# A change to a kernel

A Trainium2 kernel in raw Bass. Each change is traced through the code before it is run; then its result is given, and at the end why.

## The inputs

From the reference program:

~~~python
kernel_name = 'mk_prb_d1_jaxref_r8_e9d5bd'
_drawn_inputs = setup_inputs
def setup_inputs(seed: int=0):
    np.random.seed(seed)
    _w = jnp.asarray
    def _L0_attn_setup():
        import jax, jax.numpy as jnp
        import numpy as np
        EMB, KDIM, B, S = (128, 64, 8, 256)
        key = jax.random.key(seed)
        kx, kq, kk, kv1, kv2 = jax.random.split(key, 5)
        def xavier(k, shape):
            fan_in, fan_out = shape
            lim = (6.0 / (fan_in + fan_out)) ** 0.5
            return jax.random.uniform(k, shape, jnp.float32, -lim, lim)
        return {'x': jax.random.normal(kx, (B, S, EMB), jnp.float32), 'w_q': xavier(kq, (EMB, KDIM)), 'w_k': xavier(kk, (EMB, KDIM)), 'w_v1': xavier(kv1, (EMB, KDIM)), 'w_v2': xavier(kv2, (KDIM, EMB))}
    _L0_attn_in = _L0_attn_setup()
    def _L0_ffn_setup():
        import jax, jax.numpy as jnp
        import numpy as np
        E = 16
        H = 128
        F = 256
        TOP_K = 1
        B, S = (2, 128)
        key = jax.random.key(seed)
        ks = jax.random.split(key, 7)
        s = 0.02
        return {'hidden_states': jax.random.normal(ks[0], (B, S, H), jnp.float32), 'w_router': jax.random.normal(ks[1], (E, H), jnp.float32) * s, 'gate_up_proj': jax.random.normal(ks[2], (E, H, 2 * F), jnp.float32) * s, 'down_proj': jax.random.normal(ks[3], (E, F, H), jnp.float32) * s, 'w_gate': jax.random.normal(ks[4], (F, H), jnp.float32) * s, 'w_up': jax.random.normal(ks[5], (F, H), jnp.float32) * s, 'w_down': jax.random.normal(ks[6], (H, F), jnp.float32) * s}
    _L0_ffn_in = _L0_ffn_setup()
    _d = {'L0_attn_x': _L0_attn_in['x'], 'L0_attn_w_q': _L0_attn_in['w_q'], 'L0_attn_w_k': _L0_attn_in['w_k'], 'L0_attn_w_v1': _L0_attn_in['w_v1'], 'L0_attn_w_v2': _L0_attn_in['w_v2'], 'L0_ffn_w_router': _L0_ffn_in['w_router'], 'L0_ffn_gate_up_proj': _L0_ffn_in['gate_up_proj'], 'L0_ffn_down_proj': _L0_ffn_in['down_proj'], 'L0_ffn_w_gate': _L0_ffn_in['w_gate'], 'L0_ffn_w_up': _L0_ffn_in['w_up'], 'L0_ffn_w_down': _L0_ffn_in['w_down']}
    _x0 = _d['L0_attn_x']
    _d['L0_attn_x'] = jax.random.normal(jax.random.fold_in(jax.random.key(seed), 1), (4, 1024, 128), dtype=_x0.dtype)
    del _x0
    return _d
def setup_inputs(seed=0):
    import zlib
    import numpy as np
    out = dict(_drawn_inputs(seed))
    spreads = {}
    factors = {'L0_ffn_w_router': 8.0,
     'L0_ffn_gate_up_proj': 8.0,
     'L0_ffn_down_proj': 8.0,
     'L0_ffn_w_gate': 6.961,
     'L0_ffn_w_up': 6.905,
     'L0_ffn_w_down': 6.879}
    for name, (base, spread) in spreads.items():
        noise = np.random.default_rng([zlib.crc32(name.encode()), seed]).standard_normal(out[name].shape)
        drawn = base * np.exp(spread * noise) if base else spread * noise
        out[name] = jnp.asarray(drawn.astype(out[name].dtype))
    for name, factor in factors.items():
        out[name] = (out[name] * factor).astype(out[name].dtype)
    return out
~~~

## The kernel

This version passes the check below. Parts that the changes do not touch are left out, as marked.

~~~python
from contextlib import ExitStack
import numpy as np
import concourse.bass as bass
import concourse.mybir as mybir
from concourse.alu_op_type import AluOpType as ALU
ACT = mybir.ActivationFunctionType
AX = mybir.AxisListType
F32 = mybir.dt.float32
F32R = mybir.dt.float32r
BF16 = mybir.dt.bfloat16
I32 = mybir.dt.int32
U32 = mybir.dt.uint32
U16 = mybir.dt.uint16
P = 128
GT = 4
GC = GT * P
# ... lines 17 to 19 left out
def build(nc, x, w_small, w_gate_up, w_down, scratch, y_rows, out):
    B, S, EMB = x.shape
    NT = B * S // P
    NG = NT // GT
    BT = S // P
    BG = BT // GT
    NE, FE = w_down.shape[1], w_down.shape[2]
# ... lines 27 to 30 left out
    ID, SCORE, ROW = P, P + 1, P + 2
    VR = P + NE
    EB = NE // B
    assert NP % 6 == 0 and NE == 1 << CODE and EMB == P and BG == 2 and FC == 2 and w_gate_up.shape[2] == GC
# ... lines 35 to 41 left out
    STEPS = GT + 2 * GT
    with ExitStack() as ctx:
# ... lines 44 to 66 left out
        weh = sb("weh", [P, NE, 2 * FE], F32R)
        we_raw = nc.alloc_sbuf_tensor_at("we_raw", [P, NE, 2 * FE], F32, offset=top[0])
        wel = sb("wel", [P, NE, 2 * FE], F32R)
        wed = sb("wed", [P, NE, FE])
        identf = sb("identf", [P, P])
        identb = sb("identb", [P, P], BF16)
        causal = sb("causal", [P, P], BF16)
        before = sb("before", [P, P], BF16)
# ... lines 75 to 77 left out
        starts_b = sb("starts_b", [P, NE], BF16)
        lastf = sb("lastf", [P, NE])
        same_expert = sb("same_expert", [P, NE, NT], BF16)
        ones_e = sb("ones_e", [P, NE])
        slot_first = sb("slot_first", [1, NS])
        stats = sb("stats", [P, BT, 6])
        total, mean, diff, sq, m2, both, var, rstd = [sb(f"ln{i}", [P, BT]) for i in range(8)]
# ... lines 85 to 87 left out
        onehot = sb("onehot", [P, NE, NT], BF16)
        upto_tile = sb("upto_tile", [P, NE, NT], BF16)
# ... lines 90 to 94 left out
        slot_score = sb("slot_score", [P, NY, 2])
        blank = nc.alloc_sbuf_tensor_at("blank", [P, ROW], F32, offset=top[0])
        xe0 = sb("xe0", [P, 2, ROW])
        (rt_slots, rt_small), rt_end = overlay(top[0], [("rt_slots", [P, NT], F32), ("rt_small", [P, 3, NE], F32)])
        xe = [xe0, sb("xe1", [P, 2, ROW])]
# ... lines 100 to 104 left out
        negmax, den, rden = sb("negmax", [P, BT]), sb("den", [P, BT]), sb("rden", [P, BT])
# ... lines 106 to 110 left out
        a, a_end = overlay(top[0], [(f"xth{n}", [P, GC], F32R) for n in range(XB)]
# ... lines 112 to 114 left out
                           + [("hot_eq", [P, BT, NE], F32), ("hot_sel", [P, BT, NE], F32),
                              ("hot_first", [P, BT], F32), ("xt", [P, GC], F32)])
        xth, xtl, sg, h = a[:XB], a[XB:2 * XB], a[2 * XB:2 * XB + FC], a[2 * XB + FC:2 * XB + 2 * FC]
        hot_eq, hot_sel, hot_first, xt = a[2 * XB + 2 * FC:]
        h_last = [nc.alloc_sbuf_tensor_at(f"h_last{c}", [P, GC], F32, offset=at)
                  for c, at in enumerate((xth_at + (NG - 3) % XB * size([P, GC], F32),
                                          xth_at + (XB + (NG - 3) % XB) * size([P, GC], F32)))]
        c, c_end = overlay(att_start, [(f"prob{i}", [P, (i + 1) * P], F32) for i in PROB_ORDER]
                           + [(f"pt{n}", [P, GC], F32) for n in range(2)])
        prob, pt = [c[PROB_ORDER.index(i)] for i in range(BT)], c[BT:]
        (rt_over,), b_end = overlay(c_end, [("rt_over", [1, NS, NE], F32)])
        d, d_end = overlay(rows_start, [(f"xeh{q}", [P, 2, P], F32R) for q in range(2)]
                           + [(f"xel{q}", [P, 2, P], F32R) for q in range(2)]
# ... lines 128 to 130 left out
        xeh, xel, esg, eh, eht = [d[2 * n:2 * n + 2] for n in range(5)]
# ... lines 132 to 136 left out
        big = [psum(f"big{n}", 2 * GC) for n in range(2)]
        mid = [psum(f"mid{n}", GC) for n in range(2)]
# ... lines 139 to 151 left out
        xn_ready, xt_done = sem("xn_ready", 2), sem("xt_done", 2)
# ... lines 153 to 163 left out
        slots_ready, experts_ready = sem("slots_ready"), sem("experts_ready")
# ... lines 165 to 167 left out
        s_done, max_ready, exp_done = sem("s_done"), sem("max_ready"), sem("exp_done")
        pt_done, pt_ready, pv_done = sem("pt_done"), sem("pt_ready"), sem("pv_done")
        rden_ready, att_added, out_written = sem("rden_ready"), sem("att_added", 2), sem("out_written")
        xe_loaded, ids_kept, scores_kept = sem("xe_loaded", 2), sem("ids_kept"), sem("scores_kept")
        xet_done, xeh_ready, xel_ready = sem("xet_done"), sem("xeh_ready"), sem("xel_ready")
        egu_done, esg_ready, eh_ready = sem("egu_done"), sem("esg_ready"), sem("eh_ready")
# ... lines 174 to 176 left out
        primed = [ffn_done, *xt_done, *h_ready, *shared_added, *vr_kept, *qk_kept, s_done, k_lo_ready,
                  pv_done, pt_done, rden_ready, exp_done, pt_ready, *att_added]
# ... lines 179 to 182 left out
        def score_block(i):
            at = (i % 2) * GC if i < GT else 0
            return big[i // 2 if i < GT else i % 2], at
        def flat(ap):
            return ap.rearrange("p a b -> p (a b)")
# ... lines 188 to 200 left out
        def phase_d(eng, step, drain, between=None):
            for p in range(10):
                step(p, p % 2, (p - 2) // NY)
                if between:
                    between(p)
# ... lines 206 to 208 left out
            for p in range(NP - 2, NP + 2):
                step(p, p % 2, (p - 2) // NY)
                drain(p)
# ... lines 212 to 217 stand in the diff
        def _(sp):
            def load_x(b):
                sp.dma_start(res[:, b * BT:(b + 1) * BT, :], x_tiles[:, b * BT:(b + 1) * BT, :]
# ... lines 221 to 263 left out
            def load_rows(first_slot, q):
                sp.dma_start(xe[q][:, :, :],
                             scratch[bass.ds(first_slot, 2 * P), :].rearrange("(v p) r -> p v r", p=P)
                             ).then_inc(xe_loaded[q], 16)
            for p in range(4):
                if p >= 2:
                    sp.wait_ge(xet_done, p - 1)
                    sp.wait_ge(ids_kept, p - 1)
                    sp.wait_ge(scores_kept, p - 1)
                load_rows(p * 2 * P, p % 2)
            with sp.Fori(2, NP // 2) as i:
                first_slot = [sp.snap((2 * i + q) * 2 * P) for q in range(2)]
                used = [sp.snap(2 * i + q - 1) for q in range(2)]
                for q in range(2):
                    sp.wait_ge(xet_done, used[q])
                    sp.wait_ge(ids_kept, used[q])
                    sp.wait_ge(scores_kept, used[q])
# ... lines 281 to 290 left out
            for g in range(BG):
                sp.wait_ge(att_added[g], FIRST + B)
                store((B - 1) * BT + g * GT)
# ... lines 294 to 296 left out
        def _(pool):
            for s in primed:
                pool.sem_inc(s, FIRST)
            pool.memset(identf[:, :], 0.0).then_inc(const_step, 1)
            pool.memset(minus_half[:, :], -0.5).then_inc(const_made, 1)
            pool.wait_ge(const_step, 1)
            pool.affine_select(out=identf[:, :], in_=identf[:, :], compare_op=ALU.not_equal, fill=1.0, base=0,
# ... lines 304 to 322 left out
            pool.memset(blank[:, ID:SCORE].bitcast(I32), NO_TOKEN).then_inc(blanked, 1)
            pool.memset(blank[:, SCORE:ROW], 0.0).then_inc(blanked, 1)
# ... lines 325 to 336 left out
            pool.iota(lastf[:, :], pattern=[[-1, NE]], base=NE, channel_multiplier=0,
# ... lines 338 to 342 left out
            def weights_lo(e, part=0, parts=1):
                cols = slice(part * 2 * FE // parts, (part + 1) * 2 * FE // parts)
                pool.wait_ge(weh_ready, e + 1)
                last = pool.tensor_tensor(flat(wel[:, e:e + 1, cols]), flat(we_raw[:, e:e + 1, cols]),
# ... lines 347 to 363 stand in the diff
                pool.indirect_dma_start(scratch, bass.IndirectOffsetOnAxis(ap=slot[:, t:t + 1], axis=0),
                                        rows[:, t, :], None).then_inc(row_sent[t % FLY], 16)
                weights_lo(IN_STAGE + t // PARTS, t % PARTS, PARTS)
            for p in range(NP):
                pool.wait_ge(ids_kept, p + 1)
                pool.wait_ge(y_ready, p + 1)
                for t in range(2 * p, 2 * p + used(p)):
# ... lines 371 to 373 left out
            for g in RETURN_ORDER:
# ... lines 375 to 377 left out
                pool.tensor_tensor(flat(res[:, t, :]), flat(res[:, t, :]), flat(expert_out[:, t, :]), ALU.add
                                   ).then_inc(y_summed, 1)
        @block.vector
        def _(dve):
            mean_e, m2_e, mean_o, m2_o = (stats[:, :, i] for i in (1, 2, 4, 5))
            def ln_tiles(b, u):
                if u is None:
                    return slice(0, BT), b * (BT + 6) + 6
                return slice(u * GT, (u + 1) * GT), u * (GT + 6)
            def statistics(b, tiles):
                if not (isinstance(b, int) and b == 0):
                    dve.wait_ge(rstd_ready, 2 * b)
                for t in tiles:
                    dve.bn_stats(stats[:, t, :], flat(res[:, bass.ds(b * BT + t, 1), :])
                                 ).then_inc(ln_step, 1)
            def statistics_2(b, u=None):
                t, n0 = ln_tiles(b, u)
                dve.wait_ge(ln_step, n0 + (BT if u is None else GT))
# ... lines 396 to 398 left out
            def statistics_3(b, u=None):
                t, n0 = ln_tiles(b, u)
                dve.wait_ge(ln_step, n0 + (BT if u is None else GT) + 3)
                if u is None:
                    dve.wait_ge(xn_ready[1], b * GT)
                dve.tensor_scalar(mean[:, t], total[:, t], 0.5, None, ALU.mult).then_inc(ln_step, 1)
                dve.tensor_tensor(sq[:, t], diff[:, t], diff[:, t], ALU.mult).then_inc(ln_step, 1)
            def statistics_4(b, u=None):
                t, n0 = ln_tiles(b, u)
                dve.wait_ge(ln_step, n0 + (BT if u is None else GT) + 5)
                dve.scalar_tensor_tensor(out=both[:, t], in0=sq[:, t], scalar=P / 4, in1=m2[:, t], op0=ALU.mult,
                                         op1=ALU.add).then_inc(ln_step, 1)
            def statistics_5(b, u=None):
                t, n0 = ln_tiles(b, u)
                dve.wait_ge(ln_step, n0 + (BT if u is None else GT) + 6)
                dve.tensor_scalar(var[:, t], both[:, t], 1.0 / P, EPS, ALU.mult, ALU.add).then_inc(var_ready, 1)
            def normalize(g):
# ... lines 416 to 418 left out
                for t in range(GT):
                    dve.tensor_scalar(flat(rows[:, bass.ds(t0 + t, 1), 0:P]), flat(res[:, bass.ds(t0 + t, 1), :]),
                                      mean[:, u * GT + t:u * GT + t + 1], rstd[:, u * GT + t:u * GT + t + 1],
                                      ALU.subtract, ALU.mult).then_inc(xn_ready[u], 1)
            def xt_lo(g):
                b, u = g // 2, g % 2
                dve.wait_ge(xth_ready[u], b + 1)
                dve.tensor_tensor(xtl[g % XB][:, :], xt[:, :], xth[g % XB][:, :].bitcast(F32), ALU.subtract
                                  ).then_inc(xtl_ready[u], 1)
            def hidden(g, c):
                dve.wait_ge(sg_ready[c], g + 1)
                if g < NG - 1:
                    dve.wait_ge(ffn_done, FIRST + g)
                dve.tensor_tensor((h if g < NG - 1 else h_last)[c][:, :], sg[c][:, :], big[c][:, GC:2 * GC], ALU.mult).then_inc(h_ready[c], 1)
            def add_shared(g):
                b, u = g // 2, g % 2
                dve.wait_ge(ffn_done, FIRST + g + 1)
                r = flat(res[:, bass.ds(g * GT, GT), :])
                dve.tensor_tensor(r, acc[u][:, :], r, ALU.add).then_inc(shared_added[u], 1)
            def top_logit(g):
                b, u = g // 2, g % 2
                dve.wait_ge(vr_kept[u], FIRST + 2 * b + 2)
                dve.tensor_reduce(highest[:, bass.ds(g * GT, GT)], vr_all[:, bass.ds(g * GT, GT), P:VR], AX.X,
                                  ALU.max).then_inc(top_ready, 1)
            def to_score(g):
                b, u = g // 2, g % 2
                t = bass.ds((2 * b + u) * GT, GT)
                dve.wait_ge(tanh_ready, 2 * b + u + 1)
                dve.tensor_scalar(rows[:, t, SCORE], score[:, t], 0.5, 0.5, ALU.mult, ALU.add).then_inc(score_ready, 1)
            def choose(b, part):
                t = bass.ds(b * BT, BT)
                eq, sel, first = hot_eq[:, :, :], hot_sel[:, :, :], hot_first[:, :]
                if part == 0:
                    dve.wait_ge(top_ready, 2 * b + 2)
                    dve.tensor_tensor(eq, vr_all[:, t, P:VR], spread(highest[:, t], NE), ALU.is_equal
                                      ).then_inc(hot_step, 1)
                if part == 1:
                    dve.wait_ge(hot_step, 3 * b + 1)
                    dve.tensor_tensor(sel, eq, repeat(lastf[:, :], BT), ALU.mult).then_inc(hot_step, 1)
                if part == 2:
                    dve.wait_ge(hot_step, 3 * b + 2)
                    dve.tensor_reduce(first, sel, AX.X, ALU.max).then_inc(hot_step, 1)
                if part == 3:
                    dve.wait_ge(hot_step, 3 * b + 3)
                    dve.tensor_tensor(onehot[:, :, t].rearrange("p e t -> p t e"), sel, spread(first, NE),
                                      ALU.is_equal).then_inc(onehot_ready, 1)
            def group_statistics(u):
                dve.wait_ge(x_group_loaded[u], 16)
                statistics(0, range(u * GT, (u + 1) * GT))
# ... lines 468 to 476 left out
            xt_lo(0)
            dve.wait_ge(x_loaded[1], 16)
            statistics(1, range(BT))
            for part in (statistics_2, statistics_3, statistics_4, statistics_5):
                part(1)
            xt_lo(1)
            top_logit(0)
            normalize(2)
            hidden(0, 0)
            to_score(0)
            top_logit(1)
            dve.wait_ge(const_made, CONSTS)
            choose(0, 0)
            xt_lo(2)
            choose(0, 1)
# ... lines 492 to 533 stand in the diff
                dve.scalar_tensor_tensor(out=q_hl[KD:P, cols], in0=q_raw[KD:P, cols], scalar=float(KD) ** -0.5,
                                         in1=q_hl[KD:P, cols].bitcast(F32), op0=ALU.mult, op1=ALU.subtract
                                         ).then_inc(q_lo_ready, 1)
            def split_k(b, half):
                cols = slice(half * S // 2, (half + 1) * S // 2)
                dve.wait_ge(raw_ready, 64 * b + 64)
                dve.wait_ge(s_done, FIRST + b * BT)
# ... lines 541 to 544 left out
            def sum_tiles(part):
                dve.wait_ge(onehot_ready, B)
                e = slice(part * NE // 2, (part + 1) * NE // 2)
                dve.tensor_tensor_scan(flat(upto_tile[:, e, :]), flat(same_expert[:, e, :]), flat(onehot[:, e, :]),
                                       0.0, ALU.mult, ALU.add).then_inc(tiles_summed, 1)
            padded, ends, rounded = (rt_small[:, n, :] for n in range(3))
            def place_experts():
                dve.wait_ge(counted, 1)
                dve.tensor_scalar(rounded, mid[1][:, 0:NE], (P - 1) / 2, ROUND, ALU.add, ALU.add
# ... lines 554 to 560 left out
            def place_tokens():
                dve.wait_ge(ranked, 1)
                dve.tensor_reduce(rt_slots[:, :], mid[0][:, :].rearrange("p (e t) -> p t e", t=NT), AX.X,
                                  ALU.max).then_inc(ranks_used, 1)
                dve.wait_ge(ranks_used, 1)
                dve.tensor_scalar(slot[:, :], rt_slots[:, :], -CHOSEN, None, ALU.add).then_inc(slots_ready, 1)
            def name_experts():
                dve.tensor_tensor(rt_over[:, :, :], spread(slot_first[:, :], NE), repeat(ends[0:1, :], NS), ALU.is_ge
# ... lines 569 to 572 left out
                dve.tensor_scalar(tile_expert[:, :], tile_expert[:, :], float(NE - 1), None, ALU.min
# ... lines 574 to 582 left out
            for g in range(2, NG):
                step(g)
            for part in range(4):
                choose(B - 1, part)
            sum_tiles(0)
# ... lines 588 to 596 stand in the diff
                dve.wait_ge(s_done, FIRST + b * BT + i + 1)
                buf, at = score_block(i)
                dve.tensor_reduce(negmax[:, i:i + 1], buf[:, at:at + (i + 1) * P], AX.X, ALU.max,
                                  negate=True).then_inc(max_ready, 1)
            def sums(b):
                dve.wait_ge(exp_done, FIRST + b * BT + BT)
# ... lines 603 to 605 left out
            def add_attention(b, g):
                if isinstance(b, int) and b == B - 1:
                    dve.wait_ge(y_summed, RETURN_ORDER.index(b * BG + g) + 1)
                dve.wait_ge(rden_ready, FIRST + b + 1)
                dve.wait_ge(pv_done, FIRST + b * STEPS + (STEPS if g else GT))
                for t in range(GT):
                    r = flat(res[:, bass.ds(b * BT + g * GT + t, 1), :])
                    last = dve.scalar_tensor_tensor(
                        out=r, in0=acc[g][:, t * P:(t + 1) * P], scalar=rden[:, g * GT + t:g * GT + t + 1],
                        in1=r, op0=ALU.mult, op1=ALU.add)
                last.then_inc(att_added[g], 1)
            def first_half(b, first):
                if first:
                    for i in range(BT - 2):
                        row_max(b, i)
                        if i == 1:
                            add_shared(NG - 3)
                        if i == 4:
                            add_shared(NG - 2)
                            add_shared(NG - 1)
                row_max(b, BT - 2)
                row_max(b, BT - 1)
                if not first:
# ... lines 629 to 631 left out
            def second_half(b, following):
                if b == B - 2:
                    for i in range(2, BT - 2):
# ... lines 635 to 641 left out
                split_q_lo(following, 0)
                add_attention(b, 0)
                row_max(following, 0)
                split_q_lo(following, 1)
                row_max(following, 1)
                split_k(following, 1)
                for i in range(2, BT - 2):
                    row_max(following, i)
            def between(p):
                if p == 4:
                    split_k(B - 1, 0)
                if p == 5:
                    split_q_lo(B - 1, 0)
                if p == 6:
                    split_k(B - 1, 1)
                if p == 7:
                    split_q_lo(B - 1, 1)
            phase_c(first_half, second_half)
            def step(p, q, sent=None, r=None):
                loop = r is not None
                m = (r + 2) % NY if loop else p % NY
                if live(p - 1, loop):
                    dve.wait_ge(eht_done, p)
                    dve.wait_ge(ey_done, max(p - 2, 0) if not loop else p - 2)
                    n = used(p - 1)
                    dve.tensor_copy(eht[1 - q][:, 0:n, :, :].rearrange("p v c t -> p (v c t)"),
                                    mid[1][:, 0:n * FC * P]).then_inc(eht_ready, 1)
                if live(p, loop):
                    dve.wait_ge(esg_ready, p + 1)
                    n = used(p)
                    for v in range(n):
                        last = dve.scalar_tensor_tensor(out=eh[q][:, v, :], in0=esg[q][:, v, :],
                                                        scalar=slot_score[:, m, v:v + 1],
                                                        in1=big[q][:, v * GC + FE:(v + 1) * GC], op0=ALU.mult,
                                                        op1=ALU.mult)
                    last.then_inc(eh_ready, 1)
                if live(p + 2, loop):
                    rows_lo(p + 2, q)
# ... lines 680 to 686 stand in the diff
                if p == NP:
# ... lines 688 to 696 stand in the diff
        @block.scalar
        def _(act):
            def keep_xt(g):
                b, u = g // 2, g % 2
                act.wait_ge(xt_done[u], FIRST + b + 1)
                if g:
                    act.wait_ge(vr_done[1 - u], b + u)
                    act.wait_ge(xtl_ready[1 - u], b + u)
                act.copy(xt[:, :], acc[u][:, :]).then_inc(xt_kept[u], 1)
                act.wait_ge(xt_kept[u], b + 1)
                if g >= XB:
                    act.wait_ge(gu_done[1], g - XB + 1)
                act.copy(xth[g % XB][:, :], xt[:, :]).then_inc(xth_ready[u], 1)
            def keep_logits(g):
                b, u = g // 2, g % 2
                act.wait_ge(vr_done[u], b + 1)
                act.copy(vr_all[:, g * GT:g * GT + GT - 1, :],
                         mid[0][:, 0:(GT - 1) * VR].rearrange("p (t n) -> p t n", n=VR)).then_inc(vr_kept[u], 1)
                act.copy(flat(vr_all[:, g * GT + GT - 1:(g + 1) * GT, :]), acc[u][:, 0:VR]).then_inc(vr_kept[u], 1)
            def keep_qk(g):
                b, u = g // 2, g % 2
                act.wait_ge(qk_done[u], b + 1)
                act.copy(qk_all[:, g * GC:(g + 1) * GC], mid[1][:, :]).then_inc(qk_kept[u], 1)
            def gate(g, c):
                act.wait_ge(gu_done[c], g + 1)
                act.wait_ge(h_ready[c], FIRST + g)
                act.activation(sg[c][:, :], big[c][:, 0:GC], ACT.Silu).then_inc(sg_ready[c], 1)
# ... lines 724 to 727 left out
            def weights_hi(e):
                act.wait_ge(we_loaded[e // EB], 16)
                act.copy(flat(weh[:, e:e + 1, :]), flat(we_raw[:, e:e + 1, :])).then_inc(weh_ready, 1)
            def step(g):
# ... lines 732 to 745 stand in the diff
                act.wait_ge(raw_ready, 64 * b + 64)
                act.wait_ge(s_done, FIRST + b * BT)
                act.mul(q_hl[:, cols], q_raw[:, cols], float(KD) ** -0.5).then_inc(q_hi_ready, 1)
# ... lines 749 to 753 left out
            act.copy(wsh[:, :], ws_raw[:, QK0:DOWN0]).then_inc(ws_hi, 1)
            act.wait_ge(v12_done, 1)
            act.copy(ws_raw[:, V10:V10 + P], mid[1][:, 0:P]).then_inc(v12_kept, 1)
            keep_xt(0)
            keep_logits(0)
            keep_xt(1)
            keep_qk(0)
            gate(0, 0)
# ... lines 762 to 764 left out
            keep_xt(2)
            score_tanh(1)
            gate(0, 1)
            for g in range(2, NG):
                step(g)
            for c in range(FC):
                gate(NG - 1, c)
            load_table(ACT.Exp)
            def exp(b, i):
                act.wait_ge(max_ready, b * BT + i + 1)
                if not (isinstance(b, int) and b == 0):
                    act.wait_ge(pt_done, FIRST + (b - 1) * STEPS + (i if i < GT else GT + i) + 1)
                act.wait_ge(rden_ready, FIRST + b)
# ... lines 778 to 783 stand in the diff
                act.wait_ge(pv_done, FIRST + b * STEPS + max(n - 1, 0))
# ... lines 785 to 799 stand in the diff
                    keep_pt(b, 1)
                    keep_pt(b, 2)
                    exp(b, BT - 1)
                    keep_pt(b, 3)
                if b != B - 2:
                    keep_pt(b, GT)
            def second_half(b, following):
# ... lines 807 to 809 left out
                for n in range(GT + 1, STEPS):
                    keep_pt(b, n)
                    if following is not None and n > GT + 1 and (split_here or n > GT + 2):
                        exp(following, n - GT - 2)
                    if split_here and n == GT + 2:
                        split_q_hi(following, 1)
            def between(p):
                if p == 3:
                    split_q_hi(B - 1, 0)
                if p == 5:
                    split_q_hi(B - 1, 1)
            phase_c(first_half, second_half)
            load_table(ACT.Silu)
            def step(p, q, sent, r=None):
                loop = r is not None
                m = (r + 2) % NY if loop else p % NY
                if live(p - 2, loop):
# ... lines 827 to 830 left out
                    n = used(p - 2)
                    act.copy(flat(y[r][:, 0:n, :]), acc[q][:, 0:n * P]).then_inc(y_ready, 1)
                if live(p, loop):
                    n = used(p)
                    act.wait_ge(egu_done, 2 * p + n)
                    act.wait_ge(eh_ready, max(p - 1, 0) if not loop else p - 1)
                    act.wait_ge(scores_kept, p + 1)
                    for v in range(n):
                        last = act.activation(esg[q][:, v, :], big[q][:, v * GC:v * GC + FE], ACT.Silu,
                                              scale=slot_score[:, m, v:v + 1])
# ... lines 841 to 855 stand in the diff
                    keep_pt(B - 2, GT)
                if p == NP:
                    exp(B - 1, 0)
            phase_d(act, step, drain, between)
            phase_e(first_half, second_half)
        @block.tensor
        def _(pe):
# ... lines 863 to 869 left out
            def warm_up(n):
                for _ in range(n):
                    pe.transpose(mid[0][:, 0:P], identf[:, :], identf[:, :])
            def transpose_x(g):
# ... lines 874 to 878 left out
                for t in range(GT):
                    pe.wait_ge(xn_ready[u], b * GT + t + 1)
                    last = pe.transpose(acc[u][:, t * P:(t + 1) * P], rows[:, g * GT + t, 0:P], identf[:, :])
                last.then_inc(xt_done[u], 1)
            def project_x(g):
# ... lines 884 to 886 left out
                for t in range(GT):
                    dst = mid[0][:, t * VR:(t + 1) * VR] if t < GT - 1 else acc[u][:, 0:VR]
                    last = pe.matmul(dst, xt[:, t * P:(t + 1) * P], ws_raw[:, 0:VR], start=True, stop=True)
                last.then_inc(vr_done[u], 1)
                if g == 0:
                    transpose_x(1)
                    pe.wait_ge(ws_split, 1)
                pe.wait_ge(xtl_ready[u], b + 1)
# ... lines 895 to 905 stand in the diff
                if g + 2 < NG:
                    pe.wait_ge(vr_kept[u], FIRST + 2 * b + 4)
                else:
                    pe.wait_ge(shared_added[u], FIRST + b)
                for c in range(FC):
                    pe.wait_ge(h_ready[c], FIRST + g + 1)
                for t in range(GT):
                    for c in range(FC):
                        cols = slice(t * P, (t + 1) * P)
                        last = pe.matmul(acc[u][:, cols], (h if g < NG - 1 else h_last)[c][:, cols],
                                         ws_raw[:, DOWN0 + c * P:DOWN0 + (c + 1) * P], start=c == 0,
                                         stop=c == FC - 1)
                last.then_inc(ffn_done, 1)
# ... lines 919 to 921 left out
            pe.matmul(mid[1][:, 0:P], ws_raw[0:KD, V10:V10 + P], ws_raw[0:KD, V20:V20 + P], start=True, stop=True
# ... lines 923 to 927 left out
            gate_up(0, 0)
            project_x(1)
            transpose_x(2)
# ... lines 931 to 941 stand in the diff
                pe.wait_ge(qk_kept[1], FIRST + B)
                pe.matmul(mid[1][:, 0:NE], onesb[:, :], upto_tile[:, :, NT - 1], start=True, stop=True
                          ).then_inc(counted, 1)
            def rank():
                pe.wait_ge(starts_step, 4)
                pe.wait_ge(vr_kept[1], FIRST + 2 * B)
                pe.matmul(mid[0][:, :], before[:, :], flat(onehot[:, :, :]), start=True, stop=False)
                pe.matmul(mid[0][:, :], onesb[:, :], flat(upto_tile[:, :, :]), start=False, stop=False)
# ... lines 950 to 964 stand in the diff
                    pe.wait_ge(q_lo_ready, 2 * b + i // GT + 1)
                    pe.wait_ge(k_lo_ready, FIRST + 2 * b + i // GT + 1)
                if b == 0 and i < GT:
                    pe.wait_ge(h_ready[i // 2], FIRST + NG)
                if b == B - 1 and i < GT:
                    pe.wait_ge(eh_ready, NP - 1 + i // 2)
                pe.wait_ge(exp_done, FIRST + b * BT + (-1, -1, 0, 0, 2, 4, 5, 6)[i] if b or i > 1 else FIRST)
                buf, at = score_block(i)
                q = q_hl[:, i * P:(i + 1) * P]
                for k0 in range(0, (i + 1) * P, GC):
# ... lines 975 to 979 left out
                    last = pe.matmul(dst, q, k_lo[:, k0:k1], start=False, stop=True)
                last.then_inc(s_done, 1)
            def transposes(b, n):
                kb, c0 = block_of(n)
                g = 0 if n < GT else 1
                pe.wait_ge(exp_done, FIRST + b * BT + (g + 1) * GT)
                pe.wait_ge(pt_ready, FIRST + b * STEPS + max(n - 1, 0))
                if b == B - 2 and n == GT:
                    pe.wait_ge(xel_ready, NP)
                if b == B - 2 and n == GT + 1:
                    pe.wait_ge(eht_ready, NP)
                for r in range(c0 // P, GT):
                    last = pe.transpose(mid[n % 2][:, r * P:(r + 1) * P],
                                        prob[g * GT + r][:, kb * P:(kb + 1) * P], identf[:, :])
                last.then_inc(pt_done, 1)
            def weigh(b, n):
# ... lines 996 to 1003 left out
                pe.wait_ge(pt_ready, FIRST + b * STEPS + n + 1)
                v = flat(vr_all[:, bass.ds(b * BT + kb, 1), 0:P])
                for r in range(c0 // P, GT):
                    cols = slice(r * P, (r + 1) * P)
                    last = pe.matmul(acc[g][:, cols], pt[n % 2][:, cols], v, start=kb == 0 and r == 0,
                                     stop=True, skip_group_check=True)
# ... lines 1010 to 1019 stand in the diff
                else:
                    transposes(b, 0)
                    scores(b, BT - 1)
                if first:
                    scores(b, GT + 1)
                for n in range(GT):
                    if first and n < 2:
                        scores(b, GT + n + 2)
                    if first and n == GT - 1:
# ... lines 1029 to 1040 stand in the diff
                        transposes(b, n + 1)
                    if following is not None and n > GT + 1 and not (b == B - 2 and n == GT + 2):
                        scores(following, n - GT - 1)
                    weigh(b, n)
# ... lines 1045 to 1049 left out
            def experts(p, q):
                if q == 0:
                    word[0] = pe.value_load(words[0:1, bass.ds(p // 2, 1)])
                e = [pe.snap((word[0] >> (4 * q + n) * CODE) & (NE - 1)) for n in range(4)]
                return e[:2], e[2:]
            def gate_up(p, q, v, e, loop):
                if v == 0:
                    pe.wait_ge(xel_ready, p + 1)
                    pe.wait_ge(eh_ready, p - 1 if loop else max(p - 1, 0))
                w = [flat(m[:, bass.ds(e[v], 1), :]) for m in (weh, wel)]
                product(big[q][:, v * GC:(v + 1) * GC], (xeh[q][:, v, :], xel[q][:, v, :]), w
                        ).then_inc(egu_done, 1)
            def transpose_hidden(p, q):
                pe.wait_ge(eh_ready, p + 1)
                pe.wait_ge(eht_ready, p)
                for v in range(used(p)):
                    for c in range(FC):
                        n = v * FC + c
                        last = pe.transpose(mid[1][:, n * P:(n + 1) * P], eh[q][:, v, c * P:(c + 1) * P],
                                            identf[:, :])
                last.then_inc(eht_done, 1)
            def down(p, q, e):
                pe.wait_ge(eht_ready, p + 1)
                pe.wait_ge(y_ready, p)
                if isinstance(p, int) and p < 2:
                    pe.wait_ge(att_added[q], FIRST + B - 1 - q)
                for v in range(used(p)):
                    for c in range(FC):
                        last = pe.matmul(acc[q][:, v * P:(v + 1) * P], eht[q][:, v, c, :],
                                         flat(wed[:, bass.ds(e[v], 1), c * P:(c + 1) * P]), start=c == 0,
                                         stop=c == FC - 1)
                last.then_inc(ey_done, 1)
            def step(p, q, sent=None, r=None):
                loop = r is not None
                e, e_before = experts(p, q)
                if live(p, loop):
                    for v in range(used(p)):
                        gate_up(p, q, v, e, loop)
                if live(p - 2, loop):
                    down(p - 2, q, e_before)
                if live(p - 1, loop):
                    transpose_hidden(p - 1, 1 - q)
                if live(p + 2, loop):
                    transpose_rows(p + 2, q)
# ... lines 1094 to 1100 stand in the diff
                    scores(B - 1, 0)
                if p == NP:
                    scores(B - 1, 1)
            phase_d(pe, step, drain)
            phase_e(first_half, second_half)
# ... lines 1106 to 1112 stand in the diff
ROUND = float(1 << 30)
CODE = 4
NY = 3
RETURN_ORDER = (0, 1, 2, 3, 4, 6, 7, 5)
FLY = 4
FIRST = 1
# ... lines 1119 to 1121 left out
def kernel(L0_attn_x, L0_attn_w_q, L0_attn_w_k, L0_attn_w_v1, L0_attn_w_v2, L0_ffn_w_router,
# ... lines 1123 to 1126 left out
    F = L0_ffn_w_down.shape[1]
    E = L0_ffn_down_proj.shape[0]
# ... lines 1129 to 1133 left out
    gate_up = np.transpose(L0_ffn_gate_up_proj, (1, 0, 2))
    down = np.reshape(L0_ffn_down_proj, (E, F // P, P, P)).transpose(2, 0, 1, 3).reshape(P, E, F)
# ... lines 1136 to 1138 left out
    arrays = {"x": x, "w_small": w_small, "w_gate_up": np.ascontiguousarray(gate_up),
              "w_down": np.ascontiguousarray(down)}
# ... lines 1141 to 1146 left out
~~~

## The check

Each version is built for the chip and then run in the instruction-level simulator with its race detector on. The run must end, and the outputs must be finite and agree with the reference within bounds. A version can fail by a data race, a semaphore race, a deadlock, NaN or inf, wrong values, a read of memory that it has not written, or a refusal by the build. The simulator fills memory that was never written with NaN and refuses most reads of bytes that still belong to an earlier tile. The race detector takes semaphore waits and drains, with what follows from them, as order. Queue order serves between TensorE's matmuls and transposes, except in the row-tile case below; on another engine it does not order a compute instruction's write after an earlier compute instruction's read, whatever the distance. It also counts as data races, when nothing orders them, two engines on one PSUM bank and 32-partition quadrant, reads included; two matmuls from different row tiles of one tiling mode into one bank and quadrant; and two Pool instructions in which different Q7 cores both read or both write the same 16 partitions, the cores being counted from each operand's start partition. A wait on an engine's compute instruction covers its earlier compute instructions. Most reads of SBUF or PSUM bytes last written under another tensor's name are refused, padding included.

## Change 1, to the kernel above

~~~diff
--- before.py
+++ after.py
@@ -212,6 +212,8 @@
         def live(p, loop):
             return loop or 0 <= p < NP
         SENT = [sum(used_tiles for used_tiles in ([2] * (NP - 1) + [1])[r::NY]) for r in range(NY)]
+        def rows_at(p):
+            return mid[1 if isinstance(p, int) and p == 1 else 0]
         def used(p):
             return 1 if isinstance(p, int) and p == NP - 1 else 2
         @block.sync
@@ -347,17 +349,21 @@
                                           flat(weh[:, e:e + 1, cols]).bitcast(F32), ALU.subtract)
                 if part == parts - 1:
                     last.then_inc(wel_ready, 1)
+            def weights_beside(g, first, end):
+                pool.wait_ge(xn_ready[g % 2], (g // 2 + 1) * GT)
+                for e in range(first, end):
+                    weights_lo(e)
             for b in range(1, B):
                 for u in range(2):
                     rsqrt(b, u)
                 if b == B - 2:
-                    for e in range(IN_STAGE // 3):
-                        weights_lo(e)
-            for e in range(IN_STAGE // 3, IN_STAGE):
-                weights_lo(e)
-            pool.wait_ge(slots_ready, 1)
+                    weights_beside(NG - 4, 0, 3)
+            weights_beside(NG - 4, 3, 5)
+            weights_beside(NG - 2, 5, 9)
+            weights_beside(NG - 1, 9, IN_STAGE)
             pool.wait_ge(scratch_blank, 16)
             pool.wait_ge(score_ready, NG)
+            pool.wait_ge(slots_ready, 1)
             for t in range(NT):
                 if t >= FLY:
                     pool.wait_ge(row_sent[t % FLY], 16 * (t // FLY))
@@ -492,42 +498,39 @@
             hidden(0, 1)
             to_score(1)
             dve.wait_ge(x_loaded[2], 16)
-            statistics(2, range(BT // 2))
+            statistics(2, range(BT))
             def step(g):
                 b, u = g // 2, g % 2
                 if g > 2:
                     hidden(g - 2, 1)
-                top_logit(g)
                 if g + 1 < NG:
                     normalize(g + 1)
+                top_logit(g)
                 if u == 0:
-                    choose(b - 1, 2)
-                    if b + 1 < B:
-                        statistics(b + 1, range(BT // 2, BT))
-                    add_shared(g - 2)
                     if b + 1 < B:
                         for part in (statistics_2, statistics_3, statistics_4, statistics_5):
                             part(b + 1)
+                    choose(b - 1, 2)
                     to_score(g)
                     choose(b - 1, 3)
+                    xt_lo(g + 1)
                     hidden(g - 1, 0)
-                    xt_lo(g + 1)
+                    add_shared(g - 2)
                     if g == NG - 2:
                         split_k(0, 1)
-                        split_q_lo(0, 1)
+                        split_q_lo(0, 0)
                 elif g < NG - 1:
                     choose(b, 0)
-                    add_shared(g - 2)
                     to_score(g)
-                    hidden(g - 1, 0)
                     choose(b, 1)
                     xt_lo(g + 1)
+                    hidden(g - 1, 0)
+                    add_shared(g - 2)
                     if b + 2 < B:
                         dve.wait_ge(x_loaded[b + 2], 16)
-                        statistics(b + 2, range(BT // 2))
+                        statistics(b + 2, range(BT))
                     if g == NG - 3:
                         split_k(0, 0)
-                        split_q_lo(0, 0)
             def split_q_lo(b, half):
                 cols = slice(half * S // 2, (half + 1) * S // 2)
                 dve.wait_ge(q_hi_ready, 2 * b + half + 1)
@@ -588,9 +591,10 @@
             sum_tiles(1)
             hidden(NG - 2, 0)
             place_experts()
+            to_score(NG - 1)
             hidden(NG - 2, 1)
+            split_q_lo(0, 1)
             place_tokens()
-            to_score(NG - 1)
             hidden(NG - 1, 0)
             hidden(NG - 1, 1)
             def row_max(b, i):
@@ -680,7 +684,7 @@
             def rows_lo(p, q):
                 dve.wait_ge(xeh_ready, p + 1)
                 n = used(p)
-                dve.tensor_tensor(flat(xel[q][:, 0:n, :]), mid[0][:, 0:n * P],
+                dve.tensor_tensor(flat(xel[q][:, 0:n, :]), rows_at(p)[:, 0:n * P],
                                   flat(xeh[q][:, 0:n, :]).bitcast(F32), ALU.subtract).then_inc(xel_ready, 1)
                 dve.tensor_copy(ids[:, bass.ds(2 * p, 2)], xe[q][:, :, ID].bitcast(U32)).then_inc(ids_kept, 1)
             def drain(p):
@@ -688,9 +692,9 @@
                     row_max(B - 1, 0)
                     row_max(B - 1, 1)
             rows_lo(0, 0)
+            rows_lo(1, 1)
             sums(B - 2)
             add_attention(B - 2, 0)
-            rows_lo(1, 1)
             phase_d(dve, step, drain, between)
             phase_e(first_half, second_half)
             add_attention(B - 1, 1)
@@ -732,14 +736,14 @@
                 keep_logits(g)
                 keep_qk(g)
                 score_tanh(g)
+                gate(g - 1, 0)
+                if g + 1 < NG:
+                    keep_xt(g + 1)
                 for e in range(HIGH_FROM[g - 2], HIGH_FROM[g - 1]):
                     weights_hi(e)
                 if g == NG - 3:
                     split_q_hi(0, 0)
                     split_q_hi(0, 1)
-                gate(g - 1, 0)
-                if g + 1 < NG:
-                    keep_xt(g + 1)
                 gate(g - 1, 1)
             def split_q_hi(b, half):
                 cols = slice(half * S // 2, (half + 1) * S // 2)
@@ -778,6 +782,13 @@
                 buf, at = score_block(i)
                 act.activation(prob[i][:, 0:(i + 1) * P], buf[:, at:at + (i + 1) * P], ACT.Exp,
                                bias=negmax[:, i:i + 1], accum_out=den[:, i:i + 1]).then_inc(exp_done, 1)
+            def rows_hi(p, q, m):
+                act.wait_ge(xet_done, p + 1)
+                n = used(p)
+                act.copy(flat(xeh[q][:, 0:n, :]), rows_at(p)[:, 0:n * P]).then_inc(xeh_ready, 1)
+                if not isinstance(p, int) or p >= 3:
+                    act.wait_ge(eh_ready, p - 2)
+                act.copy(slot_score[:, m, :], xe[q][:, :, SCORE]).then_inc(scores_kept, 1)
             def keep_pt(b, n):
                 _, c0 = block_of(n)
                 act.wait_ge(pt_done, FIRST + b * STEPS + n + 1)
@@ -785,15 +796,21 @@
                 act.copy(pt[n % 2][:, c0:GC], mid[n % 2][:, c0:GC]).then_inc(pt_ready, 1)
             def first_half(b, first):
                 if first:
-                    for i in range(GT):
+                    for i in range(GT + 1):
                         exp(b, i)
+                    for n in range(GT):
+                        keep_pt(b, n)
+                        if n < GT - 1:
+                            exp(b, GT + n + 1)
+                elif b == B - 2:
                     keep_pt(b, 0)
-                    for n in range(1, GT):
-                        exp(b, GT + n - 1)
-                        keep_pt(b, n)
+                    exp(b, BT - 2)
+                    keep_pt(b, 1)
                     exp(b, BT - 1)
-                    for e in range(HIGH_FROM[-1], NE):
-                        weights_hi(e)
+                    keep_pt(b, 2)
+                    rows_hi(0, 0, 0)
+                    keep_pt(b, 3)
+                    rows_hi(1, 1, 1)
                 else:
                     keep_pt(b, 0)
                     exp(b, BT - 2)
@@ -841,15 +858,6 @@
                     last.then_inc(esg_ready, 1)
                 if live(p + 2, loop):
                     rows_hi(p + 2, q, (m + 2) % NY)
-            def rows_hi(p, q, m):
-                act.wait_ge(xet_done, p + 1)
-                n = used(p)
-                act.copy(flat(xeh[q][:, 0:n, :]), mid[0][:, 0:n * P]).then_inc(xeh_ready, 1)
-                if not isinstance(p, int) or p >= 3:
-                    act.wait_ge(eh_ready, p - 2)
-                act.copy(slot_score[:, m, :], xe[q][:, :, SCORE]).then_inc(scores_kept, 1)
-            for q in range(2):
-                rows_hi(q, q, q)
             def drain(p):
                 if p == NP - 1:
                     load_table(ACT.Exp)
@@ -895,11 +903,13 @@
                 pe.wait_ge(qk_kept[1 - u], FIRST + b + u)
                 product(mid[1][:, :], small(QK0, QK0 + P), (xth[g % XB][:, :], xtl[g % XB][:, :])
                         ).then_inc(qk_done[u], 1)
-            def gate_up(g, c):
+            def gate_up(g, c, between=None):
                 pe.wait_ge(h_ready[c], FIRST + g)
                 for n, w0 in enumerate((GATE0, UP0)):
                     last = product(big[c][:, n * GC:(n + 1) * GC], small(w0 + c * P, w0 + (c + 1) * P),
                                    (xth[g % XB][:, :], xtl[g % XB][:, :]))
+                    if between and n == 0:
+                        between()
                 last.then_inc(gu_done[c], 1)
             def down(g):
                 b, u = g // 2, g % 2
@@ -931,11 +941,12 @@
             gate_up(0, 1)
             for g in range(2, NG):
                 project_x(g)
-                down(g - 2)
                 gate_up(g - 1, 0)
                 if g + 1 < NG:
                     transpose_x(g + 1)
-                gate_up(g - 1, 1)
+                down(g - 2)
+                if g + 1 < NG:
+                    gate_up(g - 1, 1)
             def count():
                 pe.wait_ge(const_made, CONSTS)
                 pe.wait_ge(tiles_summed, 2)
@@ -950,15 +961,15 @@
                 pe.matmul(mid[0][:, :], chosen[:, :], flat(onehot[:, :, :]), start=False, stop=False)
                 pe.matmul(mid[0][:, :], per_row[:, :], spread(starts_b[:, :], NT), start=False, stop=True
                           ).then_inc(ranked, 1)
-            count()
-            gate_up(NG - 1, 0)
-            rank()
+            gate_up(NG - 2, 1, count)
+            gate_up(NG - 1, 0, rank)
             gate_up(NG - 1, 1)
             def transpose_rows(p, q):
                 pe.wait_ge(xe_loaded[q], 8 * (p - q) + 16)
-                pe.wait_ge(xel_ready, p)
+                if not isinstance(p, int) or p > 1:
+                    pe.wait_ge(xel_ready, p)
                 for v in range(used(p)):
-                    last = pe.transpose(mid[0][:, v * P:(v + 1) * P], xe[q][:, v, 0:P], identf[:, :])
+                    last = pe.transpose(rows_at(p)[:, v * P:(v + 1) * P], xe[q][:, v, 0:P], identf[:, :])
                 last.then_inc(xet_done, 1)
             def scores(b, i):
                 if i % GT == 0:
@@ -1010,10 +1021,9 @@
                 last.then_inc(pv_done, 1)
             def first_half(b, first):
                 if first:
+                    down(NG - 2)
                     for i in range(GT + 1):
                         scores(b, i)
-                        if i == 1:
-                            down(NG - 2)
                     down(NG - 1)
                     pe.wait_ge(ranks_used, 1)
                     transposes(b, 0)
@@ -1029,12 +1039,15 @@
                         weigh(b, n)
                         transposes(b, n + 1)
                         continue
+                    if b == B - 2 and n == GT - 2:
+                        pe.wait_ge(pt_ready, FIRST + b * STEPS + 1)
+                        transpose_rows(0, 0)
                     if not (b == B - 2 and n == GT - 1):
                         transposes(b, n + 1)
                     weigh(b, n)
                     if b == B - 2 and n == GT - 2:
-                        pe.wait_ge(pt_ready, FIRST + b * STEPS + n + 1)
-                        transpose_rows(0, 0)
+                        pe.wait_ge(pt_ready, FIRST + b * STEPS + 2)
+                        transpose_rows(1, 1)
             def second_half(b, following):
                 for n in range(GT, STEPS):
                     if n + 1 < STEPS:
@@ -1094,7 +1107,6 @@
             pe.wait_ge(wel_ready, NE)
             pe.wait_ge(wed_loaded, 16)
             pe.wait_ge(experts_ready, 1)
-            transpose_rows(1, 1)
             def drain(p):
                 if p == NP - 1:
                     transposes(B - 2, GT)
@@ -1106,7 +1118,7 @@
 CONSTS = 14
 PARTS = 8
 IN_STAGE = 12
-HIGH_FROM = (0, 3, 6, 9, 10, 12, 14)
+HIGH_FROM = (0, 3, 6, 9, 10, 12, 16)
 PROB_ORDER = (0, 1, 2, 7, 3, 4, 5, 6)
 XB = 3
 CHOSEN = float(1 << 20)
~~~

### Trace

1. The diff, in order.
 - `rows_at(p)`: `mid[1]` for p = 1, otherwise `mid[0]`.
 - Pool: `weights_beside` waits on `xn_ready` before groups of `weights_lo`; the `slots_ready` wait moves after `score_ready`.
 - DVE: `statistics` is whole per batch; `top_logit`, `choose`, `add_shared`, `xt_lo`, `hidden`, `split_q_lo` and `to_score` are reordered.
 - `rows_lo` reads `rows_at(p)`, and `rows_lo(1, 1)` moves earlier.
 - ACT `step`: `gate` and `keep_xt` precede `weights_hi`; `rows_hi` moves into `first_half` of batch B-2; the first batch runs five `exp` before `keep_pt`.
 - PE: `gate_up` takes a `between`; `down(g - 2)` follows `transpose_x`; `count` and `rank` run inside `gate_up`; `down(NG - 2)` precedes the scores; `transpose_rows(0, 0)` moves earlier in `first_half` of batch B-2, and `(1, 1)` moves into it.
 - `HIGH_FROM` ends at 16.

 Sizes: B = 4, BT = 8, GT = 4, NG = 8, NE = 16, STEPS = 12, FIRST = 1, GC = 512.

2. Pool weights. `weights_beside(4, 0, 3)` waits `xn_ready[0]` >= 12, which `normalize(4)` in DVE `step(3)` reaches. Could that step need a later `rsqrt`? Its `statistics(3)` waits `rstd_ready` >= 6, met by batches 0, 1 and 2, whose `rsqrt` calls come earlier on Pool. The later waits of 16 are met by `normalize(6)` and `normalize(7)`. The ranges 0-3, 3-5, 5-9 and 9-12 plus four experts in the scatter loop give `wel_ready` 16. This closes.

3. HIGH_FROM. `weights_hi(14)` and `(15)` now run in ACT `step(7)`. They wait `we_loaded[3]`, since 14 // 4 = 3; experts 12 and 13 already waited on it in that step. No new load is needed.

4. DVE statistics. For batch b, `n0` = 14b + 6, with eight `bn_stats` and six later counts; taking all eight at once leaves the totals alone. `statistics_3(b + 1)` waits `xn_ready[1]` >= 4(b + 1), reached by `normalize(2b + 1)` issued above it. `choose(b, 1)` overwrites `hot_sel` after waiting on `choose(b, 0)`, a later DVE instruction than `choose(b - 1, 3)`, so the earlier read is covered.

5. Main loop deadlock. At g = 2, `hidden(1, 0)` waits `ffn_done` >= 2, meaning `down(0)`, now after `gate_up(1, 0)` and `transpose_x(3)`. `transpose_x(3)` needs `normalize(3)`, earlier on DVE. At g = 5, `xt_lo(6)` needs `keep_xt(6)`, which needs `gate(4, 0)` and `transpose_x(6)`; neither needs `hidden(4, 0)`. At g = 7, `gate(6, 1)` needs `gate_up(6, 1, count)`; `count` needs `tiles_summed` 2, and DVE reaches both scans without that gate. `rank` needs `place_experts`, preceded by `hidden(6, 0)`, whose `down(5)` is in PE step 7. No cycle appears in the printed lines.

6. First attention batch. `down(6)` waits `shared_added[0]` >= 4, given by the priming and `add_shared` of 0, 2 and 4. ACT now runs `exp(0, 4)` before `keep_pt(0, 0)`. Formerly `keep_pt(0, 0)` came first and followed `transposes(0, 0)`, hence `down(7)`. Can `exp(0, 4)` now write `prob[4]` while `down(7)` reads `h_last`? It waits `max_ready` 5, from `row_max(4)`, which only needs `scores(0, 4)`; PE issues `down(7)` after that. If the prob overlay starts where `xth` does, `prob[4]` takes bytes 9216 to 11776 and `h_last[1]` 10240 to 12288, an overlap. The lines that set `att_start` and `xth_at` are left out, so this stays a possibility.

7. Batch B-2 = 2 on PE, with b * STEPS = 24. `transposes(b, n)` writes `mid[n % 2]`. Run by hand:
 - before the loop: `transposes(2, 0)` into `mid[0]`;
 - n = 0: `transposes(2, 1)` into `mid[1]`, then `weigh(2, 0)`;
 - n = 1: `transposes(2, 2)` into `mid[0]`, then `weigh(2, 1)`, which waits `pt_ready` >= 26;
 - n = 2: wait `pt_ready` >= 26 (FIRST + 24 + 1), then `transpose_rows(0, 0)` into `mid[0][:, 0:256]`.

 What does 26 cover? The priming gives 1 and batches 0 and 1 give 24, so 26 is `keep_pt(2, 0)` alone.

8. Does anything hold `transpose_rows(0, 0)` behind `keep_pt(2, 2)`, which reads `mid[0][:, c0:GC]`? On ACT that copy waits `pt_done` for `transposes(2, 2)` and `pv_done` for `weigh(2, 1 - 1)`. It comes after `exp(b, BT - 1)`. On PE, `transpose_rows` itself waits only `xe_loaded[0]` >= 16; its `xel_ready` wait is dropped for p <= 1. `weigh(2, 2)`, which would wait for `pt_ready` 28, now comes after. So the PE write and the ACT read are unordered in both directions.

9. Would disjoint columns save it? Even if `c0` for n = 2 is 256, leaving columns 0 to 255 unused, `mid[0]` is 512 fp32, exactly one 2 KiB bank, over all 128 partitions. The Trainium skill's PSUM page states that two engines on one bank and quadrant collide whatever the columns. The removed order, a wait for `pt_ready` FIRST + 24 + 3 after `weigh(2, 2)`, kept these accesses apart.

10. The second site repeats it. After `weigh(2, 2)`, PE waits `pt_ready` >= 27, already covered by `weigh`'s own wait, and issues `transpose_rows(1, 1)` into `mid[1]`. `transposes(2, 3)` has just filled `mid[1]`, and `keep_pt(2, 3)` on ACT still reads it, unordered. ACT's `rows_hi(0, 0, 0)` before that copy depends on the first row transpose only.

11. `rows_hi(0)` and `rows_hi(1)` wait `xet_done` 1 and 2, `rows_lo` waits `xeh_ready`, and `transposes(2, 4)` and `(2, 5)` wait `xel_ready` and `eht_ready` of NP, so the remaining `mid` readers are ordered.

12. Weighing: no deadlock or bad index was found. The unordered PE write and ACT read in one PSUM bank follow from printed lines on any schedule, at two sites; the `prob[4]` overlap is possible and would be the same kind, earlier. The forecast is a data race.

Verdict before the run: it fails with a data race (chance of passing: 6 in 100).

### Result

The version failed with a data race.

~~~text
PsumBankConflict: PSUM bank conflict (core 0): Activation READ(mid0) and the earlier PE WRITE(mid0) both use PSUM bank 4, partitions 0-31, and nothing orders them: the earlier instruction is PE instruction #546 and engine Activation is only synchronized with PE instructions through #541.
Prior Instruction I-3073 :  PE Matmult out=[dt.float32@mid0_set+128:[[512, 128], [1, 128]]] in=[dt.float32@identf_58_set:[[128, 128], [1, 128]], dt.float32@xe0_92_set+130:[[260, 128], [1, 128]]] start_tensor_calc=True stop_tensor_calc=True is_transpose=True tile_size=(128, 128) tile_position=(0, 0)  update:S[xet_done]++1
Current Instruction I-1897 : ACT TensorCopy wait:S[pv_done]>=26 out=[dt.float32@pt0_131_set+256:[[512, 128], [1, 256]]] in=[dt.float32@mid0_set+256:[[512, 128], [1, 256]]]  update:S[pt_ready]++1
~~~

## Trying a fix

Steps 7 to 10 found this fault. PE #546, on `xe0`, is `transpose_rows(0, 0)`; ACT's read with `pv_done` >= 26 is `keep_pt(2, 2)`. The `mid[0]` write needs `pt_ready` 28, and its `mid[1]` twin needs 29 for `keep_pt(2, 3)`. The two waits supply 26 and 27.

~~~diff
--- before.py
+++ after.py
@@ -1041,5 +1041,5 @@
                         continue
                     if b == B - 2 and n == GT - 2:
-                        pe.wait_ge(pt_ready, FIRST + b * STEPS + 1)
+                        pe.wait_ge(pt_ready, FIRST + b * STEPS + 3)
                         transpose_rows(0, 0)
                     if not (b == B - 2 and n == GT - 1):
@@ -1047,5 +1047,5 @@
                     weigh(b, n)
                     if b == B - 2 and n == GT - 2:
-                        pe.wait_ge(pt_ready, FIRST + b * STEPS + 2)
+                        pe.wait_ge(pt_ready, FIRST + b * STEPS + 4)
                         transpose_rows(1, 1)
             def second_half(b, following):
~~~

Waits of 28 and 29 put each row transpose after the last ACT read of its bank. `keep_pt(2, 2)` needs only `transposes(2, 2)` and `weigh(2, 0)`; `keep_pt(2, 3)` follows `rows_hi(0, 0, 0)` and needs `transposes(2, 3)` and `weigh(2, 1)`, all issued earlier, so no deadlock follows. Later `mid` users wait for `xel_ready` or `eh_ready`. The left-out overlays and the phases not yet run leave some risk; a pass is likely. Chance of passing: 88 in 100.

The patched version passed the check.

The pass confirms the cause: the raised counts supply the missing order, which cures the fault; nothing was run on a chip. The 29 was not tested alone. Given up: `transpose_rows(0, 0)` and, behind it, `transposes(2, 3)` now also wait for `keep_pt(2, 2)`, and `transpose_rows(1, 1)` waits for `keep_pt(2, 3)`. `weigh(2, 3)` already waited for `pt_ready` 29 and already followed `transpose_rows(1, 1)`. "`keep_pt(2, 2)` needs only" omits `exp(b, BT - 1)` before it on ACT. "`xel_ready` or `eh_ready`" misses `transposes(2, 5)`, which waits `eht_ready`.

## Why change 1 failed

The rule is the message's, and the Trainium skill's PSUM page agrees: a TensorE write and a ScalarE read of one bank and quadrant collide even at disjoint columns, with an error and mostly wrong read data. A chip would be harmed if the two overlap in time; not run there. Before the change, `transpose_rows(1, 1)` also wrote `mid[0]`, behind `xel_ready` >= 1, so `mid[1]` had no second writer here.

The trace in hindsight. Steps 7 to 9 decided it. Step 7 has one false number: "`weigh(2, 1)`, which waits `pt_ready` >= 26"; its wait is FIRST + 24 + 1 + 1 = 27, which still leaves `keep_pt(2, 2)` (28) uncovered. Step 9's assumed `c0` of 256 is confirmed by the message.

The second site in step 10 follows from the code but no run reported it; the patched version mends it together with the first. Step 6 left a possible `prob[4]` overlap resting on the left-out `att_start` and `xth_at`; the patched version keeps the same order and passes, so the check finds none.

To carry over. When a PSUM write moves earlier and its wait count drops, work out which engine copy that count stands for, and compare it with the last reader of that bank and quadrant, whatever columns it reads.
